# A change to a kernel

A Trainium2 kernel in raw Bass. Each change is traced through the code before it is run; then its result is given, and at the end why.

## The inputs

From the reference program:

~~~python
kernel_name = 'mk_conv_attn_hybrid_d2_conv_nhwc512_r4_e9dcb6'
~~~

The reference program's inputs, by name, type and shape:

~~~text
x: float32 [8, 48, 48, 128]
L0_conv_W_in: float32 [128, 512]
L0_conv_conv_k: float32 [3, 3, 1, 256]
L0_conv_W_xproj: float32 [256, 40]
L0_conv_W_dt: float32 [8, 256]
L0_conv_b_dt: float32 [256]
L0_conv_A_log: float32 [16]
L0_conv_Dskip: float32 [256]
L0_conv_W_dtN: float32 [256, 16]
L0_conv_b_dtN: float32 [16]
L0_conv_ln_g: float32 [256]
L0_conv_ln_b: float32 [256]
L0_conv_W_out: float32 [256, 128]
L0_conv_b_out: float32 [128]
L1_attn_norm_gamma: float32 [128]
L1_attn_w_qkv: float32 [384, 128]
L1_attn_w_out: float32 [128, 128]
L1_attn_out_gamma: float32 [128]
L1_ffn_Wg: float32 [128, 8]
L1_ffn_W1: float32 [8, 128, 384]
L1_ffn_W2: float32 [8, 384, 128]
L1_ffn_W3: float32 [8, 128, 384]
L1_ffn_b3: float32 [8, 384]
~~~

## The kernel

This version passes the check below. Parts that the changes do not touch are left out, as marked.

~~~python
# ... lines 1 to 3 stand in the diff
from concourse import mybir
ALU = mybir.AluOpType
ACT = mybir.ActivationFunctionType
AX = mybir.AxisListType
F32 = mybir.dt.float32
BF16 = mybir.dt.bfloat16
U32 = mybir.dt.uint32
I32 = mybir.dt.int32
P = 128
B, H, W, D = 8, 48, 48, 128
L = H * W
DI, NS, RK = 256, 16, 8
HV = DI // P
T = 384
ROWS = T // W
NC = L // T
TT = T // P
NT = L // P
JB = P // NS
NB = DI // JB
QD = 4
NH, DH = 8, 16
NE, F = 8, 384
MF = F // P
PARTS = 3
SC = NB * NC
N_CLEAR, N_SETUP = 3, 19
GROUPS = NC * NB // QD
XS = 3
XB = 3
AHEAD = 3
HS = 8
SZ = 3
XR = 2
WA, WB = 3, 5
UIN, UOUT, UT, HID = 7, 3, 3, 2
RG = 2
# ... lines 41 to 45 left out
CONV_READ = (12, 27)
TURN = 4
# ... lines 48 to 52 left out
LATE_READ = (19, 28)
# ... lines 54 to 74 left out
SIDE.update(uT0=0, uT1=1, uT2=0, uT3=1, uT4=1, uT5=1, lg0=0, lg1=0, rank=0, xT0=1, xT1=1, xT2=0, xT3=1)
TOP = 2
NU = (TOP * L + NE * (P - 1)) // P
NSC = TOP * NT
LAG = 2
AMONG = (81, 84, 87, 90, 93, 96, 99, 102, 107, 112, 119, 126, 132)
T_AMONG, T_LAST = 137, 220
REST = NU + LAG - len(AMONG)
TILE = tuple(SC + t for t in AMONG) + tuple(SC + T_AMONG + (T_LAST - T_AMONG) * u // (REST - 1) for u in range(REST))
T_TILE = TILE[0]
T_LOAD = T_W = T_TILE - 14
T_GATHER = tuple(2 * SC + t for t in (34, 36, 39, 41, 44, 46, 49, 51, 66, 69, 72, 75, 102, 105, 108, 111, 114, 117))
SECOND = 2
NG = NT // 2
T_SUM = tuple(T_GATHER[2 * g + 1] + SECOND + 3 for g in range(NG))
# ... lines 90 to 97 stand in the diff
    eye = np.eye(P, dtype=np.float32)
    idx = np.arange(P)
    group = (idx[:, None] // 4 == idx[None, :] // 4).astype(np.float32) / 4
    heads = (idx[:, None] // DH == idx[None, :] // DH).astype(np.float32)
    mean = np.full((P, P), 1.0 / DI, np.float32)
# ... lines 103 to 105 left out
    iota = np.broadcast_to(np.arange(NU, dtype=np.float32), (P, NU))
    before = (idx[:, None] < idx[None, :]).astype(np.float32)
    running = np.broadcast_to(np.tile((np.arange(NT) > 0).astype(np.float32), NE), (P, NE * NT))
    return {
        "eye": eye, "group": group, "heads": heads, "mean": mean, "iota": np.ascontiguousarray(iota), "before": before,
        "full": np.ones((P, P), np.float32), "running": np.ascontiguousarray(running),
# ... lines 112 to 116 left out
def expert_uses(t):
    tile_of = {at: u for u, at in enumerate(TILE)}
    uses = [f"T{u}" for u in range(2) if t == T_TILE - 3 + u]
    if tile_of.get(t, NU) < NU:
        uses.append(f"h{tile_of[t]}")
    if t - 1 in tile_of:
        uses.append(f"g{tile_of[t - 1]}")
    return uses
def shared_uses(k):
    uses = [(name, 3) for name in expert_uses(k + 2 * SC)] + [(name, 2) for name in expert_uses(k + SC)]
    uses += [(name, 1) for name in AT if AT[name] == k]
    return uses + [(f"xT{g}", -1) for g in range(EARLY) if T_TURN[g] == k]
class Around:
    def __init__(self, q, p, j, i, nx):
        self.q, self.p, self.j, self.i, self.nx = q, p, j, i, nx
# ... lines 132 to 140 stand in the diff
        if c < 0:
            return self.j, c + NC
        if c >= NC:
            return self.nx, c - NC
        return self.i, c
def build(nc, a):
    with ExitStack() as ctx:
        def sb(name, shape, dt=F32):
            return ctx.enter_context(nc.sbuf_tensor(name, shape, dt))
# ... lines 150 to 152 left out
        before, full_ones = sb("before", [P, P]), sb("full_ones", [P, P])
        iota, running = sb("iota", [P, NU]), sb("running", [P, NE, NT])
# ... lines 155 to 168 left out
        w_gate = sb("w_gate", [P, NE])
        w_up = sb("w_up", [P, WA, 2 * F])
        w_down = sb("w_down", [P, WB, F + MF])
# ... lines 172 to 177 left out
        big_u = sb("big_u", [P, NT, D + 1])
        qv = sb("qv", [P, 2, NT, D])
        xc = sb("xc", [P, 3, HV, T])
        sz = sb("sz", [P, SZ, HV, T])
        dt = sb("dt", [P, HV, T])
# ... lines 183 to 193 stand in the diff
        y_sq = sb("y_sq", [P, HV, T])
        z_tmp = y_sq
        u_in, u_t, u_out = sb("u_in", [P, UIN, D + 1]), sb("u_t", [P, UT, D]), sb("u_out", [P, UOUT, D])
        hidden, silu, g_sb = sb("hidden", [P, HID, F]), sb("silu", [P, 2, F]), sb("g_sb", [P, 2, F])
        acc_in, got = sb("acc_in", [P, RG, 2, D]), sb("got", [P, RG, TOP, 2, D])
# ... lines 199 to 214 left out
        tile_expert, expert_of = sb("tile_expert", [P, NU]), sb("expert_of", [P, 2, NU], I32)
# ... lines 216 to 226 left out
        class Sem:
            def __init__(self, name, per, unit=1, first=0):
                self.sem = ctx.enter_context(nc.semaphore(name))
                self.per, self.unit, self.first = per, unit, first
            def at(self, i, k):
                if isinstance(i, Next):
                    return i.j * (self.per * self.unit) + (self.first + (i.ahead * self.per + k) * self.unit)
                return i * (self.per * self.unit) + (self.first + k * self.unit)
        def due(engine, s, i, k):
            if i is None or (isinstance(i, int) and s.at(i, k) <= 0):
                return
            engine.wait_ge(s.sem, s.at(i, k))
# ... lines 239 to 260 left out
        for name, after in order:
# ... lines 262 to 264 left out
        ended, final_of = Around(B - 3, B - 2, B - 1, None, None), {}
# ... lines 266 to 283 left out
        def aux(name, i=None):
            return banks[use(i, name)[0]]
        def free(i, name):
            b, k, i = use(i, name)
            return aux_free[b].sem, aux_free[b].at(i, k)
        def full(i, name):
            b, k, i = use(i, name)
            return aux_full[b].sem, aux_full[b].at(i, k + 1)
        def read(i, name):
            b, k, i = use(i, name)
            return aux_free[b].sem, aux_free[b].at(i, k + 1)
        def fills(name, i=None):
            return aux_full[use(i, name)[0]].sem
        def frees(name, i=None):
            return aux_free[use(i, name)[0]].sem
# ... lines 299 to 308 left out
        def other_bank(name, *inputs):
            last = {}
# ... lines 311 to 317 left out
        s_sp = Sem("s_sp", 0)
# ... lines 319 to 330 left out
        s_xrep, s_decay, s_inflow, s_state, s_prod = (Sem(n, SC) for n in ("s_xrep", "s_decay", "s_inflow", "s_state", "s_prod"))
        s_carry, s_fold = Sem("s_carry", GROUPS), Sem("s_fold", GROUPS)
# ... lines 333 to 345 left out
        s_top, s_topexp, s_sorted = Sem("s_top", 1), Sem("s_topexp", 1), Sem("s_sorted", 2)
        dve_post, pool_post = Sem("dve_post", DVE_POST), Sem("pool_post", POOL_POST)
        s_scatter = Sem("s_scatter", NSC, 16)
        s_up = [Sem(f"s_up{b}", (NU + WA - 1 - b) // WA, 16) for b in range(WA)]
        s_down = [Sem(f"s_down{b}", (NU + WB - 1 - b) // WB, 16) for b in range(WB)]
# ... lines 351 to 356 stand in the diff
        s_out = [Sem(f"s_out{b}", (NG + RG - 1 - b) // RG, 16, first=16) for b in range(RG)]
        s_sum = Sem("s_sum", 2 * NG)
        rows_in = nc.dram_tensor("rows_in", [2 * NU * P, D + 1], F32, kind="Internal").ap()
        rows_out = nc.dram_tensor("rows_out", [2 * NU * P, D], F32, kind="Internal").ap()
        dt_dram = nc.dram_tensor("dt_dram", [2, HV, 32, QD * T], F32, kind="Internal").ap()
        t1_dram = nc.dram_tensor("t1_dram", [B, P, NT * D], F32, kind="Internal").ap()
# ... lines 363 to 368 stand in the diff
        n_const = 0
        ROW_TILES = 2 * NU
        INIT = tuple(range(0, ROW_TILES, NT))
        def parity(i):
            return (i.ahead if isinstance(i, Next) else i) % 2
        def passes(engine, run):
            run(Around(None, None, None, None, 0), NB * (TURN - 1), SC)
            run(Around(None, None, None, 0, 1), 0, SC)
            run(Around(None, None, 0, 1, 2), 0, SC)
            run(Around(None, 0, 1, 2, 3), 0, SC)
            with engine.Fori(0, B - 5, 2) as r:
                for k in range(2):
                    run(Around(*(Next(r, k + d) for d in range(5))), 0, SC)
# ... lines 382 to 384 left out
        def _(sp):
# ... lines 386 to 405 left out
            def apart():
                sp.sem_inc(s_sp.sem, 1)
# ... lines 408 to 412 left out
            def stack(w, c, n):
# ... lines 414 to 416 left out
                if n == 0:
                    if w.i is None:
                        sp.wait_ge(*read(i, f"conv1{cc}"))
# ... lines 420 to 432 left out
            def repeat(w, g):
# ... lines 434 to 444 left out
                sp.dma_start(dt_rep[:, slot].rearrange("p q t -> p (q t)"), rows).then_inc(s_rep[slot].sem, 16)
            def load_x(w, g):
# ... lines 447 to 454 left out
                elif w.i is not None:
                    sp.wait_ge(*full(w.i, f"xT{NC - 1}"))
# ... lines 457 to 473 left out
            def attention(m, t):
# ... lines 475 to 485 left out
                if t == T_AGAIN:
                    sp.wait_ge(*full(m, "qT5"))
# ... lines 488 to 492 left out
            def experts(m, t):
                if m is None:
                    return
                for u in range(NU):
                    if t == (T_LOAD + u if u < 2 else max(T_LOAD + u, TILE[u - 2] - 4)):
                        if u == 0:
                            due(sp, s_scatter, m, NSC)
                        if u >= UIN:
                            sp.wait_ge(*read(m, f"g{u - UIN + LAG}"))
                        r = P * (NU * parity(m) + u)
                        sp.dma_start(u_in[:, u % UIN, :], rows_in[r:r + P, :]).then_inc(s_uload[u % UIN].sem, 16)
                for u in range(NU):
                    if t == TILE[u + LAG] + 4:
                        sp.wait_ge(*read(m, f"g{u + LAG}"))
                        r = P * (NU * parity(m) + u)
                        sp.dma_start(rows_out[r:r + P, :], u_out[:, u % UOUT, :]).then_inc(s_ostore[u % UOUT].sem, 16)
                for g in range(NG):
                    if t == T_GATHER[2 * g]:
                        if g == 0:
                            due(sp, s_accout, m, 1)
                            apart()
                        due(sp, s_out[g % RG], m, g // RG)
                        apart()
                        sp.dma_start(acc_in[:, g % RG].rearrange("p k d -> p (k d)"),
                                     image_rows(acc_dram, m)[:, 2 * D * g:2 * D * g + 2 * D]).then_inc(s_accin[g % RG].sem, 16)
                    if t == T_SUM[g] + STORE:
                        due(sp, s_sum, m, 2 * g + 2)
# ... lines 520 to 528 stand in the diff
                        stack(w, c, n - 2)
                    if n == 13:
                        spread_dt(w, c)
                    if n == 4:
                        load_residual(w, c)
# ... lines 534 to 537 left out
                    for m, t in w.experts(k):
                        experts(m, t)
                    attention(w.j, k)
                    if w.i == 0 and k % QD == 2 and k // QD < len(INIT):
# ... lines 542 to 548 left out
            for b in range(RG):
                sp.wait_ge(s_out[b].sem, s_out[b].at(B, 0))
        @block.gpsimd
        def _(pool):
# ... lines 553 to 556 left out
            def product(i, k):
# ... lines 558 to 560 left out
                if n == 0:
                    pool.wait_ge(*read(i, f"C{c}"))
                due(pool, s_state, i, k + 1)
                due(pool, s_fold, i, (k - HS) // QD + 1)
                pool.tensor_tensor(prod[:, k % HS, :], state[:, k % HS, :], c_rep[:, c % 2, :], ALU.mult).then_inc(s_prod.sem, 1)
            def rectify(i, c):
# ... lines 567 to 569 left out
                pool.tensor_tensor(dt[:, :, :], dt[:, :, :], dt_tmp[:, :, :], ALU.add).then_inc(s_dt.sem, 1)
            def gate(i, c):
# ... lines 572 to 574 left out
                pool.wait_ge(*read(i, f"z1{c}"))
# ... lines 576 to 581 left out
            def spread_of(m, src):
# ... lines 583 to 585 left out
                pool.sem_inc(s_sp.sem, 1)
                settle(m, pool.tensor_scalar(mv[:, :, 0], mv[:, :, 0], D / 4.0, None, ALU.mult))
                pool.tensor_tensor(mv[:, :, 1], mv[:, :, 0], mv[:, :, 1], ALU.add).then_inc(s_var.sem, 1)
            def offsets(m, src):
                settle(m, pool.tensor_tensor(mv[:, :, 0], src[:, :, 1], src[:, :, 4], ALU.add))
                pool.sem_inc(s_sp.sem, 1)
                settle(m, pool.tensor_scalar(mv[:, :, 0], mv[:, :, 0], -0.5, None, ALU.mult))
                pool.tensor_tensor(nb[:, :], mv[:, :, 0], r1[:, :], ALU.mult).then_inc(s_coef.sem, 1)
            def attention(m, t):
# ... lines 595 to 628 left out
                for g in range(NC):
# ... lines 630 to 634 left out
                    if t == T_GAMMA[g] + 1:
                        due(pool, s_gam, m, g + 1)
                        due(pool, s_t1in, m, 2)
                        pool.tensor_tensor(acc[:, tiles, :], acc[:, tiles, :], k_tok[:, tiles, :], ALU.add).then_inc(s_acc.sem, 1)
            def scatter(m, t, steps):
                if m is None:
                    return
                if t == steps[NT] - 1:
                    due(pool, s_scatter, m, NT)
                    pool.sem_inc(s_sp.sem, 1)
                    pool.tensor_copy(u_weight, gw[:, 3, :]).then_inc(s_weight.sem, 1)
                if t in steps:
                    k = steps.index(t)
                    if k == 0:
                        due(pool, s_xn, m, 3 * NC)
                        due(pool, s_sorted, m, 2)
                        pool.sem_inc(s_sp.sem, 1)
                    if k == NT:
                        due(pool, s_weight, m, 1)
# ... lines 654 to 660 stand in the diff
                if u is not None and u < NU:
                    pool.wait_ge(*read(m, f"h{u}"))
                    pool.wait_ge(*read(m, f"g{u}"))
                    if u >= HID:
                        pool.wait_ge(*full(m, f"g{u - HID + LAG}"))
                    pool.tensor_tensor(hidden[:, u % HID, :], g_sb[:, u % 2, :], silu[:, u % 2, :], ALU.mult).then_inc(s_hidden.sem, 1)
                for n in range(TOP):
                    if t - SECOND * n in T_GATHER:
                        x = T_GATHER.index(t - SECOND * n)
                        g = x // 2
                        if n == 0 and x == 0:
                            for b in range(UOUT):
                                due(pool, s_ostore[b], m, s_ostore[b].per)
                        if n == 0 and x % 2 == 0:
                            due(pool, s_sum, m, 2 * (g - RG) + 2 if g >= RG else 0)
                            pool.sem_inc(s_sp.sem, 1)
# ... lines 677 to 683 stand in the diff
                        pool.tensor_tensor(first, first, got[:, g % RG, 1], ALU.add).then_inc(s_sum.sem, 1)
                    if t == T_SUM[g] + 1:
                        due(pool, s_sum, m, 2 * g + 1)
                        due(pool, s_accin[g % RG], m, g // RG + 1)
                        pool.tensor_tensor(acc_in[:, g % RG], acc_in[:, g % RG], first, ALU.add).then_inc(s_sum.sem, 1)
            def run(w, first, last):
                for k in range(first, last):
                    c, n = divmod(k, NB)
                    product(w.i, k)
                    if n == 11:
                        rectify(*w.cell(c + 1))
# ... lines 695 to 701 stand in the diff
            passes(pool, run)
        @block.tensor
        def _(pe):
            pe.wait_ge(s_const.sem, n_const)
            pe.wait_ge(s_clear.sem, N_CLEAR)
# ... lines 707 to 718 left out
            def claim(m, name):
                b, k, i = use(m, name)
                if without.get(b, 0):
                    pe.wait_ge(aux_free[b].sem, aux_free[b].at(i, k - without[b]))
                    pe.sem_inc(aux_full[b].sem, without[b])
                    pe.sem_inc(aux_free[b].sem, without[b])
# ... lines 725 to 767 left out
            def main(w, c, idx):
# ... lines 769 to 773 left out
                if before_it is not None:
                    pe.wait_ge(*read(*before_it))
# ... lines 776 to 788 left out
                else:
                    if name in ("dt0", "dt1"):
                        hf = int(name[-1])
                        pe.wait_ge(*read(i, f"conv1{cc}"))
# ... lines 793 to 823 left out
            def attend(m, name):
# ... lines 825 to 833 left out
                elif kind == "kT":
                    for x in other_bank(name, f"xnT{g}"):
                        pe.wait_ge(*read(m, x))
                    ins = pe.matmul(o[:, 0:T], w_qkv[:, D:2 * D], xn_t[:, g % 3, :], start=True, stop=True)
                elif kind == "qv":
                    for x in other_bank(name, f"xnT{2 * g // TT}", f"xnT{(2 * g + 1) // TT}"):
                        pe.wait_ge(*read(m, x))
# ... lines 841 to 909 left out
            def tile_down(m, u):
                name = f"g{u}"
                claim(m, name)
                if u < NU:
                    for k in range(MF):
                        ins = pe.matmul(aux(name)[:, P * k:P * k + P], w_up[:, u % WA, F + P * k:F + P * k + P], u_t[:, u % UT, :],
                                        start=True, stop=True)
                v = u - LAG
                if v >= 0:
                    due(pe, s_hidden, m, v + 1)
                    due(pe, s_down[v % WB], m, v // WB + 1)
                    for k in range(MF):
                        ins = pe.matmul(aux(name)[:, F:F + P], hidden[:, v % HID, P * k:P * k + P], w_down[:, v % WB, P * k:P * k + P],
                                        start=k == 0, stop=k == MF - 1)
                ins.then_inc(fills(name), 1)
# ... lines 925 to 945 left out
            def experts(m, t):
                if m is None:
                    for name in expert_uses(t):
                        without[side(name)] += 1
                    return
                for u in range(2):
                    if t == T_TILE - 3 + u:
                        claim(m, f"T{u}")
                        turn_rows(m, u, aux(f"T{u}")[:, 0:P]).then_inc(fills(f"T{u}"), 1)
                if t in tile_of:
                    tile_up(m, tile_of[t])
                if t - 1 in tile_of:
                    tile_down(m, tile_of[t - 1])
# ... lines 959 to 989 left out
        def _(act):
# ... lines 991 to 1026 left out
            def carry_over(w, m):
# ... lines 1028 to 1033 left out
                act.activation(carry[:, QD * r:QD * r + QD], state[:, s0:s0 + QD, T - 1], ACT.Copy).then_inc(s_carry.sem, 1)
# ... lines 1035 to 1037 left out
            def group_norm(i, n):
                group_mean, rate = gmv[:, 4:5], gmv[:, 5:6]
                if n == T_GM + 2:
                    act.wait_ge(*read(i, "gm"))
                    act.activation(gmv[:, 2:3], gmv[:, 3:4], ACT.Identity, bias=gmv[:, 1:2], scale=gmv[:, 3:4]).then_inc(s_gn.sem, 1)
                if n == T_GV + 1:
                    logs()
                    act.wait_ge(*full(i, "gv"))
                    act.activation(rate, aux("gv")[:, 0:1], ACT.Ln, bias=eps_ln).then_inc(frees("gv"), 1)
                    act.wait_ge(*read(i, "gv"))
                    act.activation(rate, rate, ACT.Exp, scale=-0.5).then_inc(s_gln.sem, 1)
                    due(act, s_gln, i, 1)
                    act.activation(gmv[:, 6:7], group_mean, ACT.Identity, scale=rate).then_inc(s_groot.sem, 1)
            def copy_conv(w, c, hf):
# ... lines 1052 to 1059 left out
                act.wait_ge(*full(i, use))
                act.activation(xc[:, cc % 3, hf, :], aux(use)[:, 0:T], ACT.Copy)
                act.activation(parts[:, 0, hf, :], aux(use)[:, 0:T], ACT.Copy).then_inc(s_hi.sem, 1)
            def second_part(w, c, hf):
# ... lines 1064 to 1067 left out
                act.activation(parts[:, 1, hf, :], aux(f"conv{hf}{cc}")[:, 0:T], ACT.Copy).then_inc(s_mid.sem, 1)
            def project(w, c, n):
# ... lines 1070 to 1073 left out
                for hf in range(HV):
                    use = f"dt{hf}{cc}"
                    if n == STEP[f"dt{hf}"] + 1:
                        if hf == 0 and before_it is not None:
                            due(act, s_dtdram, before_it, bc + 1)
                            act.wait_ge(*read(before_it, f"dtN{bc}"))
                        act.wait_ge(*full(i, use))
                        act.activation(dt[:, hf, :], aux(use)[:, 0:T], ACT.Relu, bias=b_dt[:, hf:hf + 1])
                        act.activation(dt_tmp[:, hf, :], aux(use)[:, 0:T], ACT.Abs, bias=b_dt[:, hf:hf + 1]).then_inc(frees(use), 1)
                if n == STEP["dt1"] + 1:
                    act.wait_ge(*read(i, f"dt1{cc}"))
                    act.activation(dt_tmp[:, :, :], dt_tmp[:, :, :], ACT.Exp, scale=-1.0).then_inc(s_soft.sem, 1)
# ... lines 1086 to 1093 left out
                if n == STEP["B"] + 1:
                    if before_it is not None:
                        act.wait_ge(*read(before_it, f"dtN{bc}"))
                    evacuate(i, f"B{cc}", b_rep[:, :], aux(f"B{cc}")[:, 0:T])
            def tanh_z(w, c, hf):
# ... lines 1099 to 1102 left out
                if hf == 0:
                    old, oc = w.cell(c - 1)
                    if old is not None:
                        act.wait_ge(*read(old, f"z1{oc}"))
                    old, oc = w.cell(c - 3)
                    if old is not None:
                        act.wait_ge(*full(old, f"var{oc}"))
                act.wait_ge(*full(i, f"z{hf}{cc}"))
                act.activation(z_tmp[:, hf, :], aux(f"z{hf}{cc}")[:, 0:T], ACT.Tanh, scale=0.5).then_inc(s_tanh.sem, 1)
            def finish(w, c, n):
# ... lines 1113 to 1116 left out
                if n == STEP["mean"] + 2:
                    act.wait_ge(*read(i, f"mean{cc}"))
                    later, lc = w.cell(c + 2)
                    if later is not None:
                        act.wait_ge(*read(later, f"z1{lc}"))
                    act.activation(y_sq[:, :, :], y[:, :, :], ACT.Square).then_inc(s_ysq.sem, 1)
                if n == STEP["var"] + 1:
                    logs()
                    act.wait_ge(*full(i, use))
                    act.activation(aux(use)[:, 0:T], aux(use)[:, 0:T], ACT.Ln, bias=eps_ln).then_inc(s_yln.sem, 1)
                if n == STEP["var"] + 2:
                    due(act, s_yln, i, cc + 1)
                    act.activation(aux(use)[:, 0:T], aux(use)[:, 0:T], ACT.Exp, scale=-0.5).then_inc(s_yrs.sem, 1)
                if n == STEP["var"] + 4:
                    act.wait_ge(*read(i, use))
# ... lines 1132 to 1134 left out
            def root(m, k, var, buf):
                logs()
                due(act, s_var, m, k)
                act.activation(buf, var, ACT.Ln, bias=eps_ln, scale=1.0 / D).then_inc(s_ln.sem, 1)
# ... lines 1139 to 1141 left out
                act.activation(buf, buf, ACT.Exp, scale=-0.5).then_inc(s_root.sem, 1)
# ... lines 1143 to 1148 left out
            def attend(m, name):
                kind, g = name.rstrip("0123456789"), int("0" + name.lstrip("abcdefghijklmnopqrstuvwxyzTE"))
                o = aux(name, m)[:, 0:T]
                if kind == "xnT":
                    if g >= 3:
                        act.wait_ge(*full(m, f"kT{g - 3}"))
                        act.wait_ge(*full(m, f"qv{(TT * (g - 3) + TT - 1) // 2}"))
# ... lines 1156 to 1163 left out
                elif kind == "ek":
                    if g == 0:
                        act.wait_ge(*full(m, "xnT5"))
                    evacuate(m, name, u_tok[:, TT * g:TT * g + TT, :], o.rearrange("p (k d) -> p k d", d=D))
                elif kind == "ao":
                    evacuate(m, name, big_k[:, T * g:T * g + T], o)
                else:
# ... lines 1171 to 1176 stand in the diff
                act.dma_start(w_up[:, u % WA, :], tall[:, 0:2 * F]).then_inc(s_up[u % WA].sem, 16)
                act.dma_start(w_down[:, u % WB, :], tall[:, 2 * F:3 * F + MF]).then_inc(s_down[u % WB].sem, 16)
            def tile_up(m, u):
                if u < NU:
                    tanhs()
                    act.wait_ge(*full(m, f"h{u}"))
                    if u + 2 < NU:
                        act.activation(u_t[:, (u + 2) % UT, :], aux(f"h{u}")[:, F:F + P], ACT.Copy).then_inc(s_ut.sem, 1)
# ... lines 1185 to 1190 stand in the diff
                if u < NU:
                    due(act, s_down[u % WB], m, u // WB + 1)
                    for k in range(MF):
                        o = slice(P * k, P * k + P)
                        ins = act.activation(g_sb[:, u % 2, o], aux(name)[:, o], ACT.Identity,
                                             bias=w_down[:, u % WB, F + k:F + k + 1])
                v = u - LAG
                if v >= 0:
                    if v >= UOUT:
                        due(act, s_ostore[v % UOUT], m, v // UOUT)
                    ins = act.activation(u_out[:, v % UOUT, :], aux(name)[:, F:F + P], ACT.Copy, scale=u_in[:, v % UIN, D:D + 1])
                ins.then_inc(frees(name), 1)
                if u + WA < NU:
                    weights(m, u + WA)
            def attention(m, t):
# ... lines 1206 to 1232 left out
                if t in T_NORM3:
                    if t == T_NORM3[0]:
                        act.wait_ge(*full(m, "ctx"))
                    normalise(m, 2, T_NORM3.index(t), acc, u_tok)
                for half in range(2):
                    if t == T_LOGIT[half] + 3:
                        n = NT // 2
                        evacuate(m, f"lg{half}", logit[:, n * half:n * half + n, :].rearrange("p t e -> p (t e)"),
                                 aux(f"lg{half}", m)[:, 0:n * NE])
                if t == T_RANK + 1:
                    evacuate(m, "rank", counts, aux("rank", m)[:, 0:NE * NT + NE])
# ... lines 1244 to 1250 stand in the diff
                    if t == T_W + 2 * u:
# ... lines 1252 to 1265 stand in the diff
                    c, n = divmod(k, NB)
                    decay(w, k + AHEAD)
# ... lines 1268 to 1274 stand in the diff
                                turn(w.nx, g)
                        if c == TURN:
                            group_norm(w.nx, n)
                    finish(w, c - 1, n)
                    project(w, c + 1, n)
                    for hf in range(HV):
                        if n == STEP[f"z{hf}"] + 1:
                            tanh_z(w, c + 2, hf)
                        at = (LATE_READ if c == TURN else CONV_READ)[hf]
                        if n == at:
                            copy_conv(w, c + 2, hf)
                        if n == at + 2:
# ... lines 1287 to 1290 left out
        def _(dve):
# ... lines 1292 to 1300 left out
            dve.tensor_copy(copy[:, :, :].rearrange("p (s b) m -> p s (b m)", s=2), prod[0:32 * PARTS, 0:2, 0:256]).then_inc(s_setup.sem, 1)
# ... lines 1302 to 1313 left out
            dve.scalar_tensor_tensor(out=b_out[:, :], in0=part[1], scalar=eye[0:PARTS, 1:2], in1=b_out[:, :],
                                     op0=ALU.mult, op1=ALU.add).then_inc(s_bias.sem, 1)
            dve.wait_ge(s_bias.sem, 6)
            dve.scalar_tensor_tensor(out=b_out[:, :], in0=part[2], scalar=eye[0:PARTS, 2:3], in1=b_out[:, :],
                                     op0=ALU.mult, op1=ALU.add).then_inc(s_setup.sem, 1)
# ... lines 1319 to 1330 left out
            def turn(i, g):
                if g == 0:
                    count[0] = 0
                dve.wait_ge(*read(i, f"xT{g}"))
                link(i, dve.bn_stats(gst[:, g, :], gx[:, 1 + ROWS * g:1 + ROWS * g + ROWS, 1:1 + W]))
            def group_norm(i, n):
                if n == T_GM - 1:
                    dve.sem_inc(s_sp.sem, 1)
                    dve.bn_aggr(gmv[:, 0:2], gst[:, :, :].rearrange("p g k -> p (g k)")).then_inc(s_gn.sem, 1)
                if n == T_GM + 1:
                    due(dve, s_gn, i, 1)
                    dve.wait_ge(*full(i, "gm"))
                    dve.tensor_scalar(gmv[:, 4:5], aux("gm")[:, 0:1], -1.0, None, ALU.mult)
                    dve.tensor_tensor(gmv[:, 3:4], gmv[:, 0:1], aux("gm")[:, 0:1], ALU.subtract).then_inc(frees("gm"), 1)
                if n == T_GN:
                    due(dve, s_groot, i, 1)
                    inner = gx[:, 1:1 + H, 1:1 + W]
                    dve.tensor_scalar(inner, inner, gmv[:, 5:6], gmv[:, 6:7], ALU.mult, ALU.add).then_inc(s_norm.sem, 1)
                    assert count[0] == dve_gn.per, count
            def inflow(w, k):
# ... lines 1351 to 1354 left out
                if n == 0:
                    dve.wait_ge(*read(i, f"dtN{c}"))
                due(dve, s_xrep, i, k + 1)
                x_n = ps_x[k % XB][:, 0:T]
                dve.tensor_tensor(x_n, x_n, db_rep[:, c % 2, :], ALU.mult).then_inc(s_inflow.sem, 1)
            def scan(i, k):
# ... lines 1361 to 1370 left out
                dve.tensor_tensor_scan(state[:, k % HS, :], dt_rep[:, g % XS, q, :], ps_x[k % XB][:, 0:T], init,
                                       ALU.mult, ALU.add).then_inc(s_state.sem, 1)
# ... lines 1373 to 1379 left out
            def third_part(w, c, hf):
# ... lines 1381 to 1385 left out
                dve.tensor_tensor(parts[:, 2, hf, :], aux(use)[:, 0:T], parts[:, 1, hf, :], ALU.subtract).then_inc(frees(use), 1)
            def drift(w, c):
# ... lines 1388 to 1391 left out
                dve.wait_ge(*full(i, use))
                dve.wait_ge(*read(i, f"B{cc}"))
                dve.scalar_tensor_tensor(out=db_rep[:, cc % 2, :], in0=aux(use)[:, 0:T], scalar=b_dtn, in1=b_rep[:, :],
                                         op0=ALU.add, op1=ALU.mult).then_inc(frees(use), 1)
            def silu_z(w, c, hf):
# ... lines 1397 to 1403 left out
                dve.scalar_tensor_tensor(out=sz[:, cc % SZ, hf, :], in0=z_tmp[:, hf, :], scalar=1.0, in1=aux(use)[:, 0:T],
                                         op0=ALU.add, op1=ALU.mult).then_inc(frees(use), 1)
            def skip(w, c, hf):
# ... lines 1407 to 1410 left out
                dve.scalar_tensor_tensor(out=y[:, hf, :], in0=xc[:, cc % 3, hf, :], scalar=d_skip[:, hf:hf + 1], in1=ps_y[:, 0:T],
                                         op0=ALU.mult, op1=ALU.add).then_inc(s_y.sem, 1)
            def finish(w, c, n):
# ... lines 1414 to 1417 left out
                if n == STEP["mean"] + 1:
# ... lines 1419 to 1421 left out
                    dve.tensor_tensor(y[:, :, :], y[:, :, :], both(aux(use)[:, 0:T]), ALU.subtract).then_inc(frees(use), 1)
                if n == STEP["var"] + 3:
                    use = f"var{cc}"
                    due(dve, s_yrs, i, cc + 1)
                    dve.wait_ge(*read(i, f"mean{cc}"))
                    dve.tensor_tensor(y[:, :, :], y[:, :, :], both(aux(use)[:, 0:T]), ALU.mult).then_inc(frees(use), 1)
                if n == STEP["out"] + 3:
                    use = f"out{cc}"
                    due(dve, s_res[cc % XR], i, cc // XR + 1)
                    dve.wait_ge(*full(i, use))
                    row = t1[:, cc % XR].rearrange("p k d -> p (k d)")
                    dve.tensor_tensor(row, aux(use)[:, 0:T], row, ALU.add).then_inc(frees(use), 1)
                if n == STEP["out"] + 4:
                    dve.wait_ge(*read(i, f"out{cc}"))
# ... lines 1436 to 1443 left out
            def route(m, n):
# ... lines 1445 to 1451 left out
                if n == 5:
                    flat = lambda v: v[:, :, :].rearrange("p e t -> p (e t)")
                    tie(m, dve.tensor_tensor_scan(flat(upto), flat(running), flat(both_of), 0.0, ALU.mult, ALU.add))
                    dve.tensor_tensor(earlier[:, :, :], upto[:, :, :], both_of[:, :, :], ALU.subtract).then_inc(s_sorted.sem, 1)
# ... lines 1456 to 1462 left out
            def largest(m, first, last):
                if first in (0, NT // 2):
                    dve.wait_ge(*read(m, f"lg{2 * first // NT}"))
                dve.sem_inc(s_sp.sem, 1)
# ... lines 1467 to 1471 left out
            def places(m, first, last):
                dve.sem_inc(s_sp.sem, 1)
# ... lines 1474 to 1477 left out
            def count_experts(m):
                dve.wait_ge(*read(m, "rank"))
# ... lines 1480 to 1493 left out
            def place_tiles(m, before_m):
                if before_m is not None:
                    due(dve, s_sum, before_m, 2 * NG)
                    dve.wait_ge(*read(before_m, f"g{NU + LAG - 1}"))
# ... lines 1498 to 1500 left out
            def place_last(m):
                tie(m, dve.tensor_reduce(tile_expert[:, :], owner[:, :, :], AX.X, ALU.add))
                dve.tensor_scalar(expert_of[:, parity(m), :], tile_expert[:, :], float(NE - 1), None, ALU.min).then_inc(s_sorted.sem, 1)
            def attention(m, t, before_m):
                if m is None:
                    return
                if t == T_KMAX:
                    count[1] = 0
                    for g in (NC - 2, NC - 1):
                        dve.wait_ge(*read(m, f"kT{g}"))
                    tie(m, dve.tensor_reduce(k_col[:, 2:3], big_k[:, :], AX.X, ALU.max))
                    dve.tensor_scalar(k_col[:, 0:1], k_col[:, 2:3], -1.0, None, ALU.mult).then_inc(s_kmax.sem, 1)
                if t == T_QMAX:
                    for g in (NT // 2 - 2, NT // 2 - 1):
                        dve.wait_ge(*read(m, f"qv{g}"))
# ... lines 1516 to 1523 left out
                if t == T_CTX + 3:
                    dve.wait_ge(*full(m, "ctx"))
                    dve.tensor_tensor(ctx_t[:, :], aux("ctx", m)[:, 0:D], heads[:, :], ALU.mult).then_inc(frees("ctx", m), 1)
                if t == T_CTX2 + 1:
                    dve.wait_ge(*full(m, "ctx2"))
                    dve.tensor_scalar(ctx_o[:, :], aux("ctx2", m)[:, 0:D], k_col[:, 3:4], DH ** -0.5, ALU.mult, ALU.mult).then_inc(frees("ctx2", m), 1)
                for g in range(NC):
                    if t == T_SEQ2 + SEQ2.index(f"ao{g}") + 2:
                        dve.wait_ge(*read(m, f"ao{g}"))
# ... lines 1533 to 1554 left out
                    route(m, 7)
                if t in (T_SORT + 5, T_SORT + 6):
                    place_rows(m, t - T_SORT - 5)
                if t == T_SORT + 7:
                    place_tiles(m, before_m)
# ... lines 1560 to 1573 stand in the diff
                    inflow(w, k + 1)
                    scan(w.i, k)
                    if w.nx is not None:
                        for g in range(NC):
                            if k - 2 == T_TURN[g]:
# ... lines 1579 to 1581 left out
                    for hf in range(HV):
                        at = (LATE_READ if c == TURN else CONV_READ)[hf]
                        if n == at + 1:
                            rest_of(w, c + 2, hf)
                        if n == at + 3:
# ... lines 1587 to 1590 left out
                    if n == STEP["out"] + TT:
                        skip(w, c, 0)
                    if n == STEP["dtN"] + 1:
                        drift(w, c + 1)
                    for hf in range(HV):
# ... lines 1596 to 1602 stand in the diff
          "out_gamma", "w_gate", "w_exp", "before", "full", "running", "eye", "group", "heads", "mean", "iota", "copy", "fold"]
def kernel(**v):
    import numpy as _np
    import concourse.bacc as _bacc
    from concourse import mybir as _mybir
    from concourse.bass_utils import run_bass_kernel_spmd as _run
# ... lines 1609 to 1612 left out
    arrays = {
        "x": v["x"].reshape(B, L, D), "w_in": v[s + "W_in"], "conv_k": v[s + "conv_k"].reshape(1, 9 * DI),
# ... lines 1615 to 1634 left out
~~~

## The check

Each version is built for the chip and then run in the instruction-level simulator with its race detector on. The run must end, and the outputs must be finite and agree with the reference within bounds. A version can fail by a data race, a semaphore race, a deadlock, NaN or inf, wrong values, a read of memory that it has not written, or a refusal by the build. The simulator fills memory that was never written with NaN and refuses most reads of bytes that still belong to an earlier tile.

## Change 1, to the kernel above

~~~diff
--- before.py
+++ after.py
@@ -1,3 +1,4 @@
+import math
 from contextlib import ExitStack
 import numpy as np
 import concourse.bass as bass
@@ -90,8 +91,9 @@
 STORE = 3
 T_SCATTER = tuple(146 + 15 * k // 8 for k in range(NT)) + tuple(183 + 15 * k // 8 for k in range(NT))
 T_SCATTER_LAST = tuple(146 + k for k in range(NT)) + tuple(165 + k for k in range(NT))
-T_HOLD, SOONEST = T_GATHER[0] - 1, 276
-ENDED, RESUMED = 34, T_SCATTER_LAST[-1] + 2
+T_HOLD, SOONEST = T_GATHER[0] - 1, 264
+ENDED, SPREAD, RESUMED = 34, T_SCATTER_LAST[0], T_SCATTER_LAST[-1] + 8
+SLOWLY = 70
 T_END = T_SUM[-1] + STORE + 1 + SC - SOONEST
 DVE_POST, POOL_POST = 30, 19
 def constants():
@@ -132,9 +134,16 @@
         self.ended = i is None and j is not None
     def experts(self, k):
         if self.ended:
-            own = [min(T_HOLD, T_W + 3 * (n - ENDED) // 2) + max(0, n - RESUMED) for n in (k, k + 1)]
+            own = [self.pace(n) for n in (k, k + 1)]
             return ((self.q, k + 2 * SC), *((self.p, t) for t in range(*own) if k >= ENDED), (self.j, k - SC + SOONEST))
         return (self.q, k + 2 * SC), (self.p, k + SC)
+    def pace(self, k):
+        if k < SPREAD:
+            return T_W + SLOWLY * (k - ENDED) // (SPREAD - ENDED)
+        first = T_W + SLOWLY
+        return min(T_HOLD, first + (T_HOLD - first) * (k - SPREAD) // (RESUMED - 6 - SPREAD)) + max(0, k - RESUMED)
+    def has_all_weights(self, m):
+        return self.ended and m in (self.p, self.j)
     def cell(self, c):
         if c < -NC:
             return self.p, c + 2 * NC
@@ -183,11 +192,19 @@
         dt_tmp = sb("dt_tmp", [P, HV, T])
         parts = sb("parts", [P, PARTS, HV, T], BF16)
         x_stack = sb("x_stack", [32 * PARTS, 2, QD * HV, T], BF16)
-        dt_rep = sb("dt_rep", [P, XS, QD, T])
+        arena = sb("arena", [P, NE * (3 * F + MF)])
+        every = arena[:, :].rearrange("p (e f) -> p e f", e=NE)
+        at = [0]
+        def of_scan(*shape):
+            n = math.prod(shape)
+            piece = arena[:, at[0]:at[0] + n]
+            at[0] += n
+            if len(shape) == 2:
+                return piece.rearrange("p (a b) -> p a b", a=shape[0])
+            return piece.rearrange("p (a b c) -> p a b c", a=shape[0], b=shape[1])
+        dt_rep, state = of_scan(XS, QD, T), of_scan(HS, T)
+        c_rep, db_rep = of_scan(2, T), of_scan(2, T)
         b_rep = sb("b_rep", [P, T])
-        db_rep = sb("db_rep", [P, 2, T])
-        c_rep = sb("c_rep", [P, 2, T])
-        state = sb("state", [P, HS, T])
         carry = sb("carry", [P, NB])
         prod = sb("prod", [P, HS, T])
         y = sb("y", [P, HV, T])
@@ -351,6 +368,7 @@
         s_uload = [Sem(f"s_uload{b}", (NU + UIN - 1 - b) // UIN, 16) for b in range(UIN)]
         s_ostore = [Sem(f"s_ostore{b}", (NU + UOUT - 1 - b) // UOUT, 16) for b in range(UOUT)]
         s_ut = Sem("s_ut", NU - 2)
+        s_every, s_plus = Sem("s_every", 0), Sem("s_plus", NU, first=-NU * (B - 2))
         s_htanh, s_hidden = Sem("s_htanh", NU), Sem("s_hidden", NU)
         s_gather = [Sem(f"s_gather{b}", (NG + RG - 1 - b) // RG * 2 * TOP, 16) for b in range(RG)]
         s_accin = [Sem(f"s_accin{b}", (NG + RG - 1 - b) // RG, 16) for b in range(RG)]
@@ -363,6 +381,8 @@
         acc_dram = nc.dram_tensor("acc_dram", [B, P, NT * D], F32, kind="Internal").ap()
         tile_of = {t: u for u, t in enumerate(TILE)}
         assert min(b - a for a, b in zip(TILE, TILE[1:])) >= 2
+        def weights_of(e, first, last):
+            return every[:, bass.ds(e, 1), first:last].rearrange("p o f -> p (o f)")
         def image_rows(dram, i):
             return dram[bass.ds(image_of(i), 1)].rearrange("o p f -> p (o f)")
         block = ctx.enter_context(nc.Block())
@@ -520,9 +540,17 @@
                         apart()
                         rows = a["out"][bass.ds(image_of(m), 1)][:, 2 * P * g:2 * P * g + 2 * P, :]
                         sp.dma_start(rows.rearrange("o (k p) d -> p (o k) d", p=P), acc_in[:, g % RG]).then_inc(s_out[g % RG].sem, 16)
+            def load_weights(m):
+                due(sp, s_state, m, SC)
+                due(sp, s_prod, m, SC)
+                due(sp, s_carry, m, GROUPS)
+                for e in range(NE):
+                    sp.dma_start(every[:, e, :], a["w_exp"][e]).then_inc(s_every.sem, 16)
             def run(w, first, last):
                 for k in range(first, last):
                     c, n = divmod(k, NB)
+                    if w.ended and k == 2:
+                        load_weights(w.j)
                     if k % QD == 0:
                         repeat(w, k // QD + XS - 1)
                     if 2 <= n < 8:
@@ -654,7 +682,7 @@
                         pool.sem_inc(s_sp.sem, 1)
                     pool.indirect_dma_start(rows_in, bass.IndirectOffsetOnAxis(ap=row_of[:, parity(m), k:k + 1], axis=0),
                                             big_u[:, k % NT, :], None).then_inc(s_scatter.sem, 16)
-            def experts(m, t):
+            def experts(m, t, all_weights):
                 if m is None:
                     return
                 u = tile_of.get(t - 3)
@@ -677,7 +705,7 @@
                         pool.indirect_dma_start(got[:, g % RG, n, x % 2, :], None, rows_out,
                                                 bass.IndirectOffsetOnAxis(ap=row_of[:, parity(m), n * NT + x:n * NT + x + 1], axis=0)
                                                 ).then_inc(s_gather[g % RG].sem, 16)
-                for g in range(NG):
+                for g in range(0 if all_weights else NG):
                     first = got[:, g % RG, 0]
                     if t == T_SUM[g]:
                         due(pool, s_gather[g % RG], m, 2 * TOP * (g // RG + 1))
@@ -695,7 +723,7 @@
                     if n == 15:
                         gate(*w.cell(c - 1))
                     for m, t in w.experts(k):
-                        experts(m, t)
+                        experts(m, t, w.has_all_weights(m))
                     attention(w.j, k)
                     scatter(w.j, k, T_SCATTER_LAST if w.ended else T_SCATTER)
                     scatter(w.p, k + SC, T_SCATTER)
@@ -1171,6 +1199,9 @@
                     if g == 0:
                         act.wait_ge(*full(m, "ctx" if kind == "qT" else "ao5"))
                     evacuate(m, name, turned[:, T * g:T * g + T], o)
+            def copy_weights(m, u):
+                e = act.value_load(expert_of[0:1, parity(m), u:u + 1], min_val=0, max_val=NE - 1)
+                act.activation(w_down[:, u % WB, :], weights_of(e, 2 * F, 3 * F + MF), ACT.Copy).then_inc(s_down[u % WB].sem, 16)
             def weights(m, u):
                 e = act.value_load(expert_of[0:1, parity(m), u:u + 1], min_val=0, max_val=NE - 1)
                 tall = a["w_exp"][bass.ds(e, 1)].rearrange("o p f -> p (o f)")
@@ -1185,6 +1216,19 @@
                     if u >= 2:
                         due(act, s_hidden, m, u - 1)
                     act.activation(silu[:, u % 2, :], aux(f"h{u}")[:, 0:F], ACT.Tanh, scale=0.5).then_inc(s_htanh.sem, 1)
+            def tile_out(m, u):
+                v = u - LAG
+                if v >= 0:
+                    act.wait_ge(*full(m, f"g{u}"))
+                    if u < NU:
+                        due(act, s_plus, m, u + 1)
+                    if v >= UOUT:
+                        due(act, s_ostore[v % UOUT], m, v // UOUT)
+                    act.activation(u_out[:, v % UOUT, :], aux(f"g{u}")[:, F:F + P], ACT.Copy,
+                                   scale=u_in[:, v % UIN, D:D + 1]).then_inc(frees(f"g{u}"), 1)
+                if u + WA < NU:
+                    act.wait_ge(*full(m, f"g{u}"))
+                    copy_weights(m, u + WA)
             def tile_down(m, u):
                 name = f"g{u}"
                 act.wait_ge(*full(m, name))
@@ -1244,7 +1288,7 @@
                 if t == T_TOP[-1][0] + 2:
                     due(act, s_top, m, 1)
                     act.activation(gw[:, 0, :], gw[:, 0, :], ACT.Exp).then_inc(s_topexp.sem, 1)
-            def experts(m, t):
+            def experts(m, t, all_weights):
                 if m is None:
                     return
                 for u in range(WA):
@@ -1252,14 +1296,22 @@
                         if u == 0:
                             due(act, s_sorted, m, 2)
                             act.sem_inc(s_sp.sem, 1)
-                        weights(m, u)
+                        if u == 0 and all_weights:
+                            act.wait_ge(s_every.sem, 16 * NE)
+                        if all_weights:
+                            copy_weights(m, u)
+                        else:
+                            weights(m, u)
                 for u in range(2):
                     if t == T_TILE - 2 + u:
                         evacuate(m, f"T{u}", u_t[:, u % UT, :], aux(f"T{u}")[:, 0:P])
                 if t - 1 in tile_of:
                     tile_up(m, tile_of[t - 1])
                 if t - 2 in tile_of:
-                    tile_down(m, tile_of[t - 2])
+                    if all_weights:
+                        tile_out(m, tile_of[t - 2])
+                    else:
+                        tile_down(m, tile_of[t - 2])
             def run(w, first, last):
                 table[0] = None
                 for k in range(first, last):
@@ -1268,7 +1320,7 @@
                     if n % QD == 1:
                         carry_over(w, (k - QD) // QD)
                     for m, t in w.experts(k):
-                        experts(m, t)
+                        experts(m, t, w.has_all_weights(m))
                     if w.nx is not None:
                         for g in range(NC):
                             if k - 1 == T_TURN[g]:
@@ -1560,14 +1612,52 @@
                 if t == T_SORT + 8:
                     place_last(m)
                     assert count[1] == DVE_POST, count
-            def experts(m, t):
+            def add_up(m, t):
+                for g in range(NG):
+                    first = got[:, g % RG, 0]
+                    if t == T_SUM[g]:
+                        due(dve, s_gather[g % RG], m, 2 * TOP * (g // RG + 1))
+                        dve.tensor_tensor(first, first, got[:, g % RG, 1], ALU.add).then_inc(s_sum.sem, 1)
+                    if t == T_SUM[g] + 1:
+                        due(dve, s_sum, m, 2 * g + 1)
+                        due(dve, s_accin[g % RG], m, g // RG + 1)
+                        dve.tensor_tensor(acc_in[:, g % RG], acc_in[:, g % RG], first, ALU.add).then_inc(s_sum.sem, 1)
+            def copy_weights(m, u):
+                if u == 0:
+                    due(dve, s_sorted, m, 2)
+                    dve.wait_ge(s_every.sem, 16 * NE)
+                    dve.wait_ge(*read(m - 1, f"g{NU + LAG - 1}"))
+                    dve.sem_inc(s_sp.sem, 1)
+                e = dve.value_load(expert_of[0:1, parity(m), u:u + 1], min_val=0, max_val=NE - 1)
+                dve.tensor_copy(w_up[:, u % WA, :], weights_of(e, 0, 2 * F)).then_inc(s_up[u % WA].sem, 16)
+            def tile_plus(m, u):
+                name = f"g{u}"
+                dve.wait_ge(*full(m, name))
+                if u < NU:
+                    due(dve, s_down[u % WB], m, u // WB + 1)
+                    for k in range(MF):
+                        o = slice(P * k, P * k + P)
+                        ins = dve.tensor_scalar(g_sb[:, u % 2, o], aux(name)[:, o], w_down[:, u % WB, F + k:F + k + 1], None, ALU.add)
+                    ins.then_inc(s_plus.sem if u >= LAG else frees(name), 1)
+                    if u < LAG:
+                        dve.sem_inc(s_plus.sem, 1)
+                if u + WA < NU:
+                    copy_weights(m, u + WA)
+            def experts(m, t, all_weights):
                 if m is None:
                     return
+                if all_weights:
+                    add_up(m, t)
+                    for u in range(WA):
+                        if t == T_W + 2 * u:
+                            copy_weights(m, u)
                 u = tile_of.get(t - 2)
                 if u is not None and u < NU:
                     due(dve, s_htanh, m, u + 1)
                     dve.scalar_tensor_tensor(out=silu[:, u % 2, :], in0=silu[:, u % 2, :], scalar=1.0, in1=aux(f"h{u}")[:, 0:F],
                                              op0=ALU.add, op1=ALU.mult).then_inc(frees(f"h{u}"), 1)
+                if u is not None and all_weights:
+                    tile_plus(m, u)
             def run(w, first, last):
                 for k in range(first, last):
                     c, n = divmod(k, NB)
@@ -1596,7 +1686,7 @@
                         if n == STEP[f"z{hf}"] + 2:
                             silu_z(w, c + 2, hf)
                     for m, t in w.experts(k):
-                        experts(m, t)
+                        experts(m, t, w.has_all_weights(m))
                     attention(w.j, k, w.q)
             passes(dve, run)
 _ORDER = ["x", "w_in", "conv_k", "w_xp", "w_dt", "w_dtn", "w_out", "b_out", "vecs", "norm_gamma", "w_qkv", "w_proj",
~~~

### Trace

1. Diff, in order.
- Constants: SOONEST 276 to 264, RESUMED to T_SCATTER_LAST[-1]+8, new SPREAD and SLOWLY.
- `Around.pace` and `has_all_weights`: tile schedule of images B-2 and B-1 in the ended pass.
- `arena` replaces dt_rep, state, c_rep and db_rep, with the view `every`.
- Semaphores `s_every` and `s_plus`, and helper `weights_of`.
- SP `load_weights` at k == 2 of the ended pass.
- Pool: sums skipped when `all_weights`.
- ACT: `copy_weights` to w_down, and `tile_out`.
- DVE: `add_up`, `copy_weights` to w_up, and `tile_plus` writing g_sb.

2. Shapes. NB = 32, NC = 6, SC = 192, GROUPS = 48, NU = 5624 // 128 = 43, and TILE has 45 entries from 273 to 412. Arena is 8*(1152+3) = 9240 floats. Pieces are 3*4*384 = 4608, 8*384 = 3072, 768 and 768, 9216 in all. They fit, are disjoint, and growth is 96 bytes per partition. The rearranges give the old shapes.

3. Schedule. SPREAD = 146 and RESUMED = 182+8 = 190. pace(34) = 259 = T_W; pace(146) = 329 from either branch's formula; pace(184) = 329+88 = 417 = T_HOLD; pace(190) = 417; pace(191) = 418. The ranges [pace(k), pace(k+1)) skip and repeat nothing. Image j = 7 has t = k+72, so T_W falls at k = 187 and its first tile at k = 201. Image p = 6 has run every t up to 416 by k = 183. Image q = 5 has t = k+384, and its last tile_down on ACT (t = 414) is at k = 30, before p begins at 34.

4. Does the weight load overwrite live scan data? `load_weights` waits for `s_state` at (7, 192), `s_prod` at (7, 192) and `s_carry` at (7, 48). Scan consumes dt_rep and, through inflow, db_rep; product consumes state and c_rep; carry_over reads state. These three counts cover the printed readers. Writers of dt_rep (repeat, decay), c_rep and db_rep are upstream of scan or product. The last group's carry comes from ACT at k = 1 of the ended pass, as (1-4)//4 = -1. The body's first lines are left out, but the semaphore's period of 48 per image counts that group. SP stands at k = 2 by then, so the ACT step precedes it in schedule.

5. `s_every`: eight DMAs of 16 give 128 = 16*NE, and both ACT and DVE wait for the full 128 before u = 0. Overlap on one semaphore is harmless because only the final total is awaited. The Trainium skill says on its DMA page that only the full count means the data has landed, and that is what is used.

6. w_up reuse. DVE initial copies at T_W wait `read(m - 1, "g44")`, so PE has ended all tiles of the previous image. For a middle tile u = 10, DVE waits full g10, then writes slot 13%3 = 1, the slot of tile 10. tile_up(10) and the gate matmul of g10 are the last readers, and PE completes in order. The last copy is u = 39 into tile 42. `s_up` gets 16 per copy, matching unit 16.

7. w_down reuse. tile_out(u) writes slot (u+3)%5, last held by tile u-2. PE read it in g{u}, awaited as full. DVE read its bias in tile_plus(u-2), and ACT has waited `s_plus` for u+1. For u = 0 and 1 no `s_plus` wait occurs. Their slots 3 and 4 belonged to tiles 38 and 39 of the previous image. For m = 7, ACT had already waited `s_plus` 43 at tile 42 of image 6. For m = 6, ACT itself read the biases, and its later wait for full g44 of image 5 covers those reads, since PE fills g44 only after ACT's earlier `frees` of that bank. The initial slots 0 to 2 (old tiles 40 to 42) are covered by the same wait plus full g44.

8. `s_plus` values. first = -43*6, so at(6,k) = k and at(7,k) = 43+k. Tiles 0 and 1 add through `dve.sem_inc`, tiles 2 to 42 through the instruction: 43 per image. The first wait needs 3, which requires the tile 2 instruction itself. A sequencer increment may precede completion of tiles 0 and 1, but their data is signalled by `frees(name)`. Could image 7's early increments satisfy image 6's wait for 43? DVE first waits read(6, g44) in copy_weights, which follows ACT's tile 42 wait. That closes it.

9. PSUM bank of g{u}: DVE reads columns 0:384 and ACT 384:512 of one bank. The Trainium skill's PSUM page makes such simultaneous reads a collision even on disjoint columns. ACT's read follows `due(act, s_plus, m, u + 1)`, so DVE has finished. For u = 0, 1 ACT does not touch the bank; for 43, 44 DVE does not.

10. g_sb[u%2] against Pool's hidden(u-2): the old guard was ACT's own `s_hidden` wait. DVE waits `s_htanh` u+1, incremented after that ACT wait. For u = 0, 1 the earlier image's hidden 41 and 42 precede g43 and g44, and DVE waited read of g44. Pool's `read(m, g{u})` comes from DVE when u < 2 and otherwise from ACT after `s_plus`.

11. Cycle check: tile_plus(u) needs s_down of u (ACT tile_out(u-3)) and full g{u}; g{u} needs hidden(u-2), which needs read g{u-2}. PE tile_up(u) needs DVE tile_plus(u-3). In t these are t_{u-3}+2 < t_u, given spacing of at least 2. Each of these dependences points to an earlier t, even with three t values in one k. The order of bank uses for the ended pass is in left-out lines, so cannot be checked.

12. Sums. Pool sums q until t = 507, k = 123. Image 6 gathers from k = 191, and Pool first waits `s_sum` at (6,0). DVE's add waits the gather, so the change of incrementing engine is ordered. Image 6's last sum begins at k = 279; image 7 gathers at k = 346.

13. u_out at image 7, v = 0 has no ostore wait. Pool's wait on all ostores of 6 is at k = 191, and hidden(7,0) is at k = 204 on Pool; g2 depends on it, so ACT's write is ordered. For 6 against 5: Pool k = 34, hidden near k = 61. u_in reuse follows SP's read(6,g44) wait at t = 416, before k = 187.

14. Operand legality: tensor_scalar with a PSUM input and an SBUF [P,1] pointer, tensor_copy and Copy in SBUF are all legal. value_load on DVE reads expert_of after `s_sorted` 2. An engine increment of 16 stands against the Trainium skill's overview listing compute increments as 1; whether the builder refuses a larger step is not stated. That is a residual risk.

15. Weighing. No fault follows from printed lines. The riskiest access is the weight DMA over the scan arena, closed by the `s_state`, `s_prod` and `s_carry` waits. Next is the shared g bank, closed by `s_plus`. The residual risks are hidden bank ordering and the increment of 16. The forecast is a pass.

Verdict before the run: it passes the check (chance of passing: 77 in 100).

### Result

The version passed the check. It also gave the right result on a Trainium2 chip.

## Why change 1 passed

A near version failed with a data race:

~~~text
RaceCondition: Single-core race (core 0)
WRITE(w_up) without proper synchronization with prior op READ(w_up) which is PE instruction #8977, but this WRITE is only synchronized with PE instructions through #8976.
Prior Instruction I-25539 :  PE Matmult wait:S[g_free]>=666 out=[dt.float32@ps_g_set:[[512, 128], [1, 128]]] in=[dt.float32@u_t_set:[[384, 128], [1, 128]], dt.float32@w_up_set+384:[[2304, 128], [1, 128]]] start_tensor_calc=True stop_tensor_calc=True tile_size=(128, 128) tile_position=(0, 0) 
Current Instruction I-52955 : DVE TensorCopy out=[dt.float32@w_up_set:[[2304, 128], [1, 768]]] in=[dt.float32@arena_set:R[DVE_tmp_52960][[9240, 128], [1, 768]]]  update:S[s_up0]+=16
~~~

From that version to this one:

~~~diff
--- before.py
+++ after.py
@@ -92,5 +92,5 @@
 T_SCATTER = tuple(146 + 15 * k // 8 for k in range(NT)) + tuple(183 + 15 * k // 8 for k in range(NT))
 T_SCATTER_LAST = tuple(146 + k for k in range(NT)) + tuple(165 + k for k in range(NT))
-T_HOLD, SOONEST = T_GATHER[0] - 1, 276
+T_HOLD, SOONEST = T_GATHER[0] - 1, 264
 ENDED, SPREAD, RESUMED = 34, T_SCATTER_LAST[0], T_SCATTER_LAST[-1] + 8
 SLOWLY = 70
@@ -1627,4 +1627,5 @@
                     due(dve, s_sorted, m, 2)
                     dve.wait_ge(s_every.sem, 16 * NE)
+                    dve.wait_ge(*read(m - 1, f"g{NU + LAG - 1}"))
                     dve.sem_inc(s_sp.sem, 1)
                 e = dve.value_load(expert_of[0:1, parity(m), u:u + 1], min_val=0, max_val=NE - 1)
~~~

The easiest place to break is the first DVE refill of `w_up` for image 6, the first image that DVE refills. Before the change ACT alone refilled it by DMA, and ACT's `tile_down` first does `act.wait_ge(*full(m, name))`, so ACT had passed PE's last read of the old tiles before it filled again. Now DVE writes `w_up[:, u % WA, :]` with `tensor_copy`. In `copy_weights` for u == 0, `s_sorted` and `s_every` say nothing about the previous image's PE reads. For image 7 DVE's own `tile_plus` has by then waited for full g44 of image 6, since that stands at k = 183 and the refill at k = 187; image 5 had no `tile_plus`. The line that does is `dve.wait_ge(*read(m - 1, f"g{NU + LAG - 1}"))`, g44: ACT releases it after PE filled it, and PE matmuls complete in program order (the Trainium skill's TensorE page).

The near version lacks that line. Its message names a PE Matmult reading `w_up_set+384`, the gate half, with `w_up[:, u % WA, F + P * k:...]` in `tile_down`, against a DVE TensorCopy updating `s_up0`, so slot 0. DVE was ordered through PE #8976, one short of #8977. Slot 0 last holds tile 42, whose g42 matmuls are likely the read named. The near version also has SOONEST 276, which puts image 7's first refill at k = 175, before g44 of image 6; what 264 alone does is not run.

The trace in hindsight. Step 6 decided it: it names `read(m - 1, "g44")` and the last `w_up` readers. Step 12's k = 279 and k = 346 lie past 192, which fits `T_END` = 506 + 3 + 1 + 192 - 264 = 438 as the end of the ended pass, though the call that uses it is left out. Steps 4 and 11 rested partly on left-out lines. The result settles the hidden bank order and the increment of 16, for simulator and chip run alike.

To carry over. When refilling a shared weight buffer moves to another engine, check that the new writer itself waits for the last matmul that read the previous image's tiles, not only for its new data.
